# A change to a kernel

A Trainium2 kernel in raw Bass. Each change is traced through the code before it is run; then its result is given, and at the end why.

## The inputs

From the reference program:

~~~python
kernel_name = 'mk_gnn_preln_d2_gnn_r32_90ce99'
~~~

The reference program's inputs, by name, type and shape:

~~~text
x: float32 [3125, 128]
src: int32 [53125]
dst: int32 [53125]
edge_attr_64: float32 [53125, 64]
edge_weight: float32 [53125]
L0_gnn_W_lin: float32 [128, 128]
L0_gnn_b_lin: float32 [128]
L0_gnn_W_edge: float32 [64, 128]
L0_gnn_b_edge: float32 [128]
L1_gnn_W1: float32 [128, 128]
L1_gnn_b1: float32 [128]
L1_gnn_W2: float32 [128, 128]
L1_gnn_b2: float32 [128]
~~~

## The kernel

This version passes the check below. Parts that the changes do not touch are left out, as marked.

~~~python
from contextlib import ExitStack
import concourse.bass as bass
from concourse import mybir
F32 = mybir.dt.float32
BF16 = mybir.dt.bfloat16
I32 = mybir.dt.int32
ALU = mybir.AluOpType
ACT = mybir.ActivationFunctionType
P = 128
BANK = 512
def build_graph_layers(nc, x, src, dst, edge_attr, edge_weight, W_lin, b_lin, W_edge, b_edge,
                       W1, b1, W2, b2, out):
    N, D = x.shape
    E, DE = edge_attr.shape
    T = -(-N // P)
    NP = T * P
    NR = N - (T - 1) * P
    C = -(-E // P)
    ER = E - (C - 1) * P
    K = 4
    PL = C // K
    LROW = K * P
    LR = E - (PL - 1) * LROW
    DX = DE + 2
    NB = -(-NP // BANK)
# ... lines 26 to 33 stand in the diff
    UNITS = C // UNIT
    assert C % UNIT == 0 and T % 2 == 1
    table = nc.dram_tensor("node_table", [NP, D], F32, kind="Internal").ap()
    records = nc.dram_tensor("records", [T * P * TC, REC], F32, kind="Internal").ap()
    wmat = nc.dram_tensor("wmat", [NP, N], F32, kind="Internal").ap()
    with ExitStack() as ctx:
        def sb(name, shape, dt=F32):
            return ctx.enter_context(nc.sbuf_tensor(name, shape, dt))
        def sem(name):
            return ctx.enter_context(nc.semaphore(name))
        def psum(name, shape, dt=F32):
            return ctx.enter_context(nc.psum_tensor(name, shape, dt))
        x_sb = sb("x_sb", [P, T, D])
        z_sb = sb("z_sb", [P, T, D])
# ... lines 48 to 53 left out
        wslot = arena[:, :].rearrange("p (k n) -> p k n", k=4)
        iota_n = arena[:, 0:NP]
        onehot = arena[:, NP:3 * NP].rearrange("p (k n) -> p k n", k=2)
        arena_b = arena[:, :].bitcast(BF16)
# ... lines 58 to 64 stand in the diff
        last_row = sb("last_row", [P, NR])
        ohd = sb("ohd", [P, 4, P])
        ohs = sb("ohs", [P, 4, P])
        ohw = sb("ohw", [P, 4, P])
        second = sb("second", [P, 2, 2 * P + DX])
        hslot = sb("hslot", [P, 4, D])
        iotaF = sb("iotaF", [P, P])
        iotaD = sb("iotaD", [P, P])
        pcol = sb("pcol", [P, 1])
        ident = sb("ident", [P, P])
# ... lines 75 to 77 left out
        spread = sb("spread", [T, T, P], BF16)
        zeros = sb("zeros", [P, BANK])
        ones_col = sb("ones_col", [P, 1])
        listI = sb("listI", [P, 2, LROW + 1], I32)
        listF = sb("listF", [P, 3, LROW])
        scratch = sb("scratch", [P, 9 * C])
        ti = scratch[:, 0:3 * C].bitcast(I32).rearrange("p (k c) -> p k c", k=3)
        tf = scratch[:, 3 * C:9 * C].rearrange("p (k c) -> p k c", k=6)
        parts = [scratch[:, q * (NP // 2):(q + 1) * (NP // 2)].bitcast(BF16) for q in range(2)]
        parts.append(sumT[:, 0:NP // 2].bitcast(BF16))
        shiB = sb("shiB", [P, C], BF16)
        dhiB = sb("dhiB", [P, C], BF16)
        cumB = sb("cumB", [T, C], BF16)
        before = sb("before", [P, C])
        bad = sb("bad", [P, 4])
# ... lines 93 to 99 stand in the diff
        bufI = sb("bufI", [1, T], I32)
        unitF = sb("unitF", [1, T])
        unitI = sb("unitI", [1, T + 1], I32)
        flagI = sb("flagI", [1, 1], I32)
# ... lines 104 to 112 left out
        w2 = sb("w2", [P, D])
        b1s = sb("b1s", [P, D])
        b2s = sb("b2s", [P, D])
        stats = sb("stats", [P, T, 6])
# ... lines 117 to 122 stand in the diff
        coef = sb("coef", [P, 2, T])
        sel = sb("sel", [P, 1])
        acc = psum("acc", [P, 8 * BANK])
        work = [acc[:, (6 + q) * BANK:(7 + q) * BANK] for q in range(2)]
# ... lines 127 to 136 stand in the diff
        hi_ready = sem("hi_ready")
        oh_src_ready = sem("oh_src_ready")
        oh_dst_ready = sem("oh_dst_ready")
        tot_done = sem("tot_done")
# ... lines 141 to 152 left out
        ln_std = sem("ln_std")
        z_ready = sem("z_ready")
# ... lines 155 to 163 left out
        stage_in = [sem(f"stage_in{k}") for k in range(NSTG)]
        scattered = [sem(f"scattered{k}") for k in range(NSTG)]
# ... lines 166 to 174 left out
        parts_ready = sem("parts_ready")
# ... lines 176 to 192 left out
        deg_sqrt = sem("deg_sqrt")
        out_done = sem("out_done")
        dve_chain = sem("dve_chain")
        fast_chain = sem("fast_chain")
# ... lines 197 to 205 stand in the diff
        EDGE_ADDS = (4, 8, 12, 16, 20)
        FROM = 3
        ADD = 1
        PIECES = 6 * 2 * 3
        def pieces_at(j):
            twos = PIECES - (TC - FROM)
            first = max(0, j - FROM) + min(max(0, j - FROM), twos)
# ... lines 213 to 233 left out
        def build_tiles(eng, body):
            for par in range(2):
                body(0, par)
            with eng.Fori(1, T // 2) as tt:
                for par in range(2):
                    body(tt, par)
            body(T // 2, 0)
# ... lines 241 to 263 stand in the diff
            sp.dma_start(we[0:DE, :], W_edge).then_inc(weights_in, 16)
            sp.dma_start(we[DE:DE + 1, :], b_lin.rearrange("(a d) -> a d", a=1)).then_inc(weights_in, 16)
# ... lines 266 to 294 stand in the diff
                        stage_load(n + 1, k)
                def next_units(first, end):
                    with sp.If(first < end):
                        with sp.Fori(first, end) as n:
                            refill(n, range(NSTG))
                def unit(t):
# ... lines 301 to 308 stand in the diff
                def tile_records(t, par):
                    first, end = unit(t), unit(t + 1)
                    with sp.If(first < end):
                        next_units(first, end - 1)
                        held = sp.value_load(heldI[0:1, bass.ds(t, 1)], min_val=1, max_val=NSTG)
# ... lines 314 to 323 left out
                ends = [sp.value_load(tailI[0:1, q:q + 1], min_val=1, max_val=2 * NSTG) for q in range(2)]
                for n in range(2 * NSTG):
                    k = n % NSTG
                    sp.wait_ge(scattered[k], (UNITS - 1 + n // NSTG) * 16 * STG)
# ... lines 328 to 335 left out
                for r in range(2):
                    def load_weights(q, c):
                        k = slot_of(r, c)
                        sp.wait_ge(w_used, q * 4 + (c + 1 + r * T))
# ... lines 340 to 347 stand in the diff
                        sp.wait_ge(chunk_done, 2 * i + k + 1)
                        sp.dma_start(erow[:, k, 0:DE], edge_attr[bass.ds(i * (2 * P) + k * P, P), :]).then_inc(erow_in[k], 16)
                sp.wait_ge(chunk_done, C - 1)
                sp.dma_start(erow[:, 0, 0:DE], edge_attr[(C - 2) * P:(C - 1) * P, :]).then_inc(erow_in[0], 16)
                sp.wait_ge(chunk_done, C)
                sp.dma_start(erow[0:ER, 1, 0:DE], edge_attr[(C - 1) * P:E, :]).then_inc(erow_in[1], 16)
                for r in range(3):
                    sp.wait_ge(z_ready, r + 1)
                    if r:
                        sp.wait_ge(sum_done, (r + 1) * NB)
                    sp.dma_start(table.rearrange("(t p) f -> p t f", p=P), z_sb[:, :, :]).then_inc(table_out, 16)
                    sp.wait_ge(table_out, 16 * (r + 1))
            for g in range(NB):
                sp.wait_ge(rows_done, 2 * NB + g + 1)
                lo, hi = group(g)[0], group(g)[-1] + 1
                if hi == T:
                    sp.dma_start(out[(T - 1) * P:N, :], z_sb[0:NR, T - 1, :]).then_inc(out_done, 16)
                else:
                    sp.dma_start(out[lo * P:hi * P, :].rearrange("(t p) f -> p t f", p=P), z_sb[:, lo:hi, :]).then_inc(out_done, 16)
# ... lines 367 to 406 stand in the diff
                        scatter(k, c, ER if k == NSTG - 1 and c == STG - 1 else P)
            with pool.Else():
                pool.iota(iota_n, [[1, NP]], base=0, channel_multiplier=0,
                          allow_small_or_imprecise_dtypes=True).then_inc(gen_consts, 1)
                pool.memset(erow[:, :, :], 1.0).then_inc(gen_consts, 1)
                for r in range(3):
                    pool.wait_ge(table_out, 16 * (r + 1))
                    with pool.Fori(0, HALF) as i:
                        for k in range(2):
                            pool.wait_ge(idx_ready, 2 * i + k + 1 + r * C)
                            pool.wait_ge(msg_ready, 2 * i + k + 1 + r * C)
                            pool.sem_inc(pool_turn, 1)
                            pool.indirect_dma_start(
                                out=gath[:, k, :], out_offset=None, in_=table[:, :],
# ... lines 421 to 428 stand in the diff
                    act.activation(dstT[0:n, lo:hi], acc[0:n, lo:hi], ACT.Copy).then_inc(sum_copied, 1)
            fast = sorted_fits(act)
            with act.If(fast):
                def weigh(tt, u):
# ... lines 433 to 435 left out
                    act.wait_ge(ohd_ready, tt * (2 * TC) + u + 1)
                    act.activation(ohw[:, s, :], ohs[:, s, :], ACT.Copy,
                                   scale=rec[:, (u // TC) % 2, j, DE + 1:DE + 2]).then_inc(ohw_ready, 1)
                AHEAD = 2
                def take_last(t):
                    act.wait_ge(last_added, t)
                    act.activation(last_row[:, :], work[0][:, 3 * P:3 * P + NR], ACT.Copy).then_inc(last_taken, 1)
                def store_row(tt, par, q):
# ... lines 444 to 446 left out
                    act.dma_start(wmat[bass.ds(tt * (2 * P) + par * P, P), cols], rows[:, par, 1, cols]).then_inc(w_out[par], 16)
                def tile(tt, par):
                    t = tt * 2 + par
                    first = isinstance(tt, int) and tt == 0 and par == 0
                    before_ = (tt, 0) if par else (tt - 1, 1)
                    for j in range(TC):
# ... lines 453 to 463 left out
                        act.wait_ge(built, tt * (2 * TC) + (u + 5))
                        if j == 4 and not first:
                            take_last(tt * 2 + par)
                        if j == TC - 1:
                            act.activation(second[:, par, 0:2 * P], work[j % 2][:, 0:2 * P], ACT.Copy).then_inc(rec_free, 1)
                            act.activation(second[:, par, 2 * P:2 * P + DX], work[j % 2][:, 2 * P:2 * P + DX],
                                           ACT.Copy).then_inc(evac, 1)
                            continue
                        n = nodes_of(j)
# ... lines 473 to 478 stand in the diff
                build_tiles(act, tile)
                for q in range(STORES):
                    store_row(T // 2, 0, q)
# ... lines 482 to 484 left out
                for g, (lo, hi) in enumerate(banks):
                    if g < NB - 1:
                        act.activation(sumT[:, lo:hi], acc[:, lo:hi], ACT.Copy).then_inc(sum_copied, 1)
                    act.wait_ge(edge_t, g + 1)
                    act.activation(edgeT[0:DX, lo:hi], work[g % 2][0:DX, 0:hi - lo], ACT.Copy).then_inc(sum_copied, 1)
                    if g == 1:
                        act.wait_ge(w_out[0], 16 * STORES * (T // 2 + 1))
                        act.sem_inc(w_stored, 1)
                act.wait_ge(sum_copied, 2 * NB - 1)
                act.sem_inc(sum_copied, 1)
# ... lines 495 to 500 left out
            act.activation(std[:, :], std[:, :], ACT.Sqrt).then_inc(ln_std, 1)
            for r in range(2):
                with act.If(fast):
                    def scale_rows(q, c):
                        k, t = slot_of(r, c), q * 4 + c
                        act.wait_ge(w_used, t + (1 + r * T))
                        if r == 0:
                            act.activation(hslot[:, k, :], row_of(x_sb, t), ACT.Relu, bias=coef[:, 1, bass.ds(t, 1)],
                                           scale=coef[:, 0, bass.ds(t, 1)]).then_inc(h_ready, 1)
                        else:
                            act.wait_ge(rows_done, q + (NB + c // 4 + 1))
                            act.activation(hslot[:, k, :], row_of(z_sb, t), ACT.Relu,
                                           scale=dinv[:, bass.ds(t, 1)]).then_inc(h_ready, 1)
                    def row_of(a, t):
                        return a[:, bass.ds(t, 1), :].rearrange("p a f -> p (a f)")
                    if r == 0:
                        act.wait_ge(coef_ready, 1)
                    weight_tiles(act, scale_rows)
# ... lines 519 to 532 stand in the diff
                mm = pe.matmul(tot, pick[:, T - 1 - j:2 * T - 1 - j], oh_src[:, j, :], start=(j == 0), stop=(j == T - 1))
            mm.then_inc(tot_done, 1)
            pe.wait_ge(cum_ready, 1)
            for j in range(T):
                if j >= 4:
                    pe.wait_ge(rank_taken, j - 3)
                o = acc[:, (j % 4) * BANK:(j % 4) * BANK + C]
                pe.matmul(o, triB[:, :], oh_src[:, j, :], start=True, stop=False)
                pe.matmul(o, spread[:, j, :], cumB[:, :], start=False, stop=True).then_inc(rank_done, 1)
            G = 5
# ... lines 543 to 550 stand in the diff
            mm.then_inc(pairs_done, 1)
            pe.wait_ge(pairs_copied, 1)
            for g in range(G):
                mm = pe.matmul(acc[0:T, 4 * BANK:4 * BANK + T], ident[0:G * T, g * T:(g + 1) * T],
                               cnt[0:G * T, g * T:(g + 1) * T], start=(g == 0), stop=(g == G - 1))
            mm.then_inc(count_done, 1)
# ... lines 557 to 560 left out
            pe.matmul(acc[0:1, 6 * BANK + 64:6 * BANK + 65], bad[:, 2:3], ones_col[:, :], start=True, stop=True).then_inc(bad_done, 1)
# ... lines 562 to 565 left out
            def chunk_sums(r):
                n = DX if r == 0 else P
                clear_sums(n, banks)
                with pe.Fori(0, HALF) as i:
                    for k in range(2):
# ... lines 571 to 578 left out
                        for lo, hi in banks:
                            mm = pe.matmul(acc[0:n, lo:hi], lhs, onehot[:, k, lo:hi], start=False, stop=False,
                                           skip_group_check=True)
                        mm.then_inc(chunk_done, 1)
                if r >= 2:
                    for t in range(T):
                        mm = pe.matmul(acc[:, t * P:(t + 1) * P], z_sb[:, t, :], ident[:, :], start=False,
                                       stop=False, skip_group_check=True)
                else:
                    mm = pe.matmul(acc[0:n, NP - P:NP], zeros[:, 0:n], zeros[:, 0:P], start=False, stop=False,
                                   skip_group_check=True)
                mm.then_inc(sum_done, 1)
                pe.wait_ge(sum_done, r * NB + 1)
                pe.sem_inc(sum_done, NB - 1)
            def project(r, g):
                for t in group(g):
                    cols = slice(t * P, (t + 1) * P)
                    mm = pe.matmul(acc[:, cols], sumT[:, cols], (wl, w1, w2)[r][:, :], start=True, stop=(r > 0))
                    if r == 0:
                        mm = pe.matmul(acc[:, cols], edgeT[0:DX, cols], we[0:DX, :], start=False, stop=True)
                mm.then_inc(proj_done, 1)
            fast = sorted_fits(pe)
            with pe.If(fast):
                pe.sem_inc(built, 4)
                pe.sem_inc(row_summed, 2)
                clear_sums(P, banks[:6])
                pe.wait_ge(parts_ready, 1)
# ... lines 606 to 612 left out
                def sum_row_last(t, par):
                    for q in range(3):
                        mm = pe.matmul(work[0][:, 3 * P:3 * P + NR], parts[q][:, bass.ds(t * P, P)],
# ... lines 616 to 618 left out
                def chunk(tt, par, j):
# ... lines 620 to 628 left out
                    for n in pieces[:1]:
                        mm = sum_row(tt * 2 + (par - 1), 1 - par, n)
# ... lines 631 to 660 left out
                def turn_edges(g):
                    if g >= 2:
                        pe.wait_ge(sum_copied, 2 * g - 2)
                    for t in group(g):
                        mm = pe.transpose(work[g % 2][0:DX, (t % 4) * P:(t % 4 + 1) * P], edge_acc[:, t, :], ident[:, :])
                    mm.then_inc(edge_t, 1)
# ... lines 667 to 674 left out
            with pe.Else():
# ... lines 676 to 679 left out
                for t in range(T):
                    mm = pe.matmul(acc[:, 7 * BANK + t:7 * BANK + t + 1], edgeT[0:DX, t * P:(t + 1) * P], sel[0:DX, :],
                                   start=True, stop=True)
                mm.then_inc(deg_done, 1)
# ... lines 684 to 687 left out
            for r in range(1, 3):
                with pe.If(fast):
                    def weigh_tile(q, c):
# ... lines 691 to 694 left out
                        for b, (lo, hi) in enumerate(banks):
                            hi = min(hi, N)
                            first = isinstance(q, int) and t == 0
                            if first:
                                pe.wait_ge(rows_done, (r - 1) * NB + b + 1)
                            mm = pe.matmul(acc[:, lo:hi], hslot[:, k, :], wslot[:, k, lo:hi], start=first,
                                           stop=False, skip_group_check=True)
                            if isinstance(q, int) and t == T - 1:
                                mm.then_inc(sum_done, 1)
                        if not (isinstance(q, int) and t == T - 1):
                            mm.then_inc(w_used, 1)
                        else:
                            pe.wait_ge(sum_done, (r + 2) * NB)
                            pe.sem_inc(w_used, 1)
                    weight_tiles(pe, weigh_tile)
                with pe.Else():
                    pe.wait_ge(rows_done, r * NB)
                    pe.wait_ge(z_ready, r + 1)
# ... lines 713 to 717 left out
        def _(dve):
            def chained(done):
                count = [0]
                def link(ins):
                    count[0] += 1
                    ins.then_inc(done, 1)
                    dve.wait_ge(done, count[0])
                return link
            link, link_fast, link_general = chained(dve_chain), chained(fast_chain), chained(general_chain)
            def wide(col):
                return col.unsqueeze(2).broadcast_to([P, T, D])
# ... lines 729 to 754 stand in the diff
            dve.tensor_copy(shiB[:, :], ti[:, 2, :])
            dve.tensor_copy(dhiB[:, :], listI[:, 0, 0:C])
            dve.tensor_copy(tf[:, S_HI, :], ti[:, 2, :]).then_inc(hi_ready, 1)
            dve.tensor_copy(tf[:, D_HI, :], listI[:, 0, 0:C]).then_inc(hi_ready, 1)
            dve.wait_ge(hi_ready, 2)
            for j in range(T):
                dve.tensor_scalar(oh_src[:, j, :], shiB[:, :], float(j), None, ALU.is_equal).then_inc(oh_src_ready, 1)
            dve.wait_ge(pool_consts, 6)
            dve.tensor_scalar(ti[:, 0, :], ti[:, 0, :], P - 1, None, ALU.bitwise_and)
            dve.tensor_scalar(ti[:, 1, :], ti[:, 1, :], P - 1, None, ALU.bitwise_and)
            dve.tensor_tensor(tf[:, D_LO, :], tf[:, S_HI, :], tf[:, D_HI, :], ALU.is_equal)
            dve.tensor_scalar(tf[:, WR, :], tf[:, S_HI, :], -1.0 / P, T / P, ALU.mult, ALU.add)
            link(dve.scalar_tensor_tensor(out=tf[:, S_HI, :], in0=tf[:, D_HI, :], scalar=float(P * TC), in1=tf[:, S_HI, :],
                                          op0=ALU.mult, op1=ALU.add))
# ... lines 769 to 775 stand in the diff
            link(last)
            tot = acc[0:T, 7 * BANK:7 * BANK + C]
            dve.wait_ge(tot_done, 1)
            link(dve.tensor_copy(tf[0:T, POS, :], tot))
# ... lines 780 to 784 left out
            dve.tensor_copy(cumB[:, :], ti[0:T, 2, :]).then_inc(cum_ready, 1)
            for j in range(T):
                dve.wait_ge(rank_done, j + 1)
                if j >= 2:
                    dve.wait_ge(rank_taken, j - 1)
# ... lines 790 to 798 stand in the diff
            dve.tensor_scalar(listI[:, 0, 0:C], ti[:, 2, :], P - 1, None, ALU.bitwise_and)
            link(dve.tensor_scalar(listI[:, 1, 0:C], ti[:, 2, :], P, None, ALU.bitwise_and))
            dve.tensor_copy(tf[:, WR, :], listI[:, 0, 0:C])
            link(dve.tensor_copy(tf[:, POS, :], listI[:, 1, 0:C]))
            link(dve.scalar_tensor_tensor(out=tf[:, S_HI, :], in0=tf[:, WR, :], scalar=float(TC), in1=tf[:, S_HI, :],
# ... lines 804 to 815 stand in the diff
            dve.tensor_reduce(rowsum[:, :], acc[0:T, 4 * BANK:4 * BANK + T], mybir.AxisListType.X, ALU.add).then_inc(rowsum_ready, 1)
            link(dve.scalar_tensor_tensor(out=cnt[0:T, 0:T], in0=ident[0:T, 0:T], scalar=-float(P),
                                          in1=acc[0:T, 4 * BANK:4 * BANK + T], op0=ALU.mult, op1=ALU.add))
            link(dve.tensor_reduce(bad[0:T, 1:2], cnt[0:T, 0:T], mybir.AxisListType.X, ALU.max))
            link(dve.tensor_scalar(bad[0:T, 1:2], bad[0:T, 1:2], -float(P), 0.0, ALU.add, ALU.max))
            link(dve.tensor_tensor(bad[:, 2:3], bad[:, 0:1], bad[:, 1:2], ALU.add))
            dve.wait_ge(cum_done, 1)
            ends = acc[0:1, 6 * BANK:6 * BANK + T]
# ... lines 824 to 834 stand in the diff
                                          op0=ALU.mult, op1=ALU.add))
            dve.tensor_scalar(heldI[:, :], heldI[:, :], NSTG, 1, ALU.add, ALU.max)
            link(dve.tensor_scalar(unitF[:, 0:1], unitI[:, T - 3:T - 2], float(UNITS - 2), None, ALU.is_gt))
            link(dve.tensor_tensor(bad[0:1, 2:3], bad[0:1, 2:3], unitF[:, 0:1], ALU.add))
# ... lines 839 to 857 stand in the diff
                dve.tensor_copy(slotF[:, k, :], metaP[:, :, bass.ds(2 * i + k, 1)].rearrange("p f a -> p (f a)")).then_inc(ew_ready, 1)
            def one_hot(k):
                dve.tensor_scalar(onehot[:, k, :], iota_n, slotF[:, k, 0:1], None, ALU.is_equal).then_inc(oh_ready, 1)
            def weigh_rows(r):
                with dve.Fori(0, HALF) as i:
                    for k in range(2):
# ... lines 864 to 866 left out
                        dve.tensor_copy(slotI[:, k, :], metaP[:, 1, bass.ds(2 * i + k, 1)]).then_inc(idx_ready, 1)
# ... lines 868 to 870 left out
                        dve.tensor_scalar(msg[:, k, :], gath[:, k, :], ones_col[:, :] if r == 0 else slotF[:, k, 2:3],
                                          None, ALU.mult).then_inc(msg_ready, 1)
            fast = sorted_fits(dve)
# ... lines 874 to 885 stand in the diff
                    par, j, s = (u // TC) % 2, u % TC, u % 4
                    r = rec[:, par, j, :]
                    if j == 0:
                        dve.wait_ge(rec_in[par], tt * 16 + (16 + 16 * (u // (2 * TC))))
                    dve.wait_ge(built, tt * (2 * TC) + (u + 1))
                    dve.tensor_scalar(ohd[:, s, :], iotaD[:, :], r[:, DE + 3:DE + 4], None, ALU.is_equal)
                    ins = dve.tensor_scalar(ohs[:, s, :], iotaF[:, :], r[:, DE + 2:DE + 3], None, ALU.is_equal)
                    if j in WEIGHED:
                        ins = dve.tensor_scalar(ohw[:, s, :], iotaF[:, :], r[:, DE + 2:DE + 3], r[:, DE + 1:DE + 2],
                                                ALU.is_equal, ALU.mult)
                    ins.then_inc(ohd_ready, 1)
                AHEAD = 3
                def tile(tt, par):
                    t = tt * 2 + par
                    for j in range(TC):
                        u = par * TC + j
                        first = isinstance(tt, int) and tt == 0 and par == 0
# ... lines 903 to 910 left out
                def add_second(t, par):
                    dve.wait_ge(evac, t * TC + TC)
                    at = rows[:, par, :, bass.ds(t * P, P)]
                    dve.tensor_tensor(at, at, second[:, par, 0:2 * P].rearrange("p (m n) -> p m n", m=2),
                                      ALU.add).then_inc(row_ready, 1)
                    at = edge_acc[:, bass.ds(t, 1), :].rearrange("p a f -> p (a f)")
                    dve.wait_ge(edge_added, t + 2)
                    dve.tensor_tensor(at, at, second[:, par, 2 * P:2 * P + DX], ALU.add).then_inc(second_added, 1)
                def add_edges(t, par, q):
# ... lines 920 to 922 left out
                    ins = dve.tensor_tensor(edge_acc[:, part, :], edge_acc[:, part, :], edge_row[:, par, part, :], ALU.add)
                    if q == len(EDGE_ADDS) - 1:
                        ins.then_inc(edge_added, 1)
                def add_last(t):
                    dve.wait_ge(last_taken, t + 1)
                    dve.tensor_tensor(sumT[:, 6 * BANK:N], sumT[:, 6 * BANK:N], last_row[:, :],
                                      ALU.add).then_inc(last_added, 1)
# ... lines 930 to 938 left out
            with dve.Else():
                dve.sem_inc(chunk_done, 2)
# ... lines 941 to 948 left out
                dve.sem_inc(msg_ready, 2)
# ... lines 950 to 1025 left out
~~~

## The check

Each version is built for the chip and then run in the instruction-level simulator with its race detector on. The run must end, and the outputs must be finite and agree with the reference within bounds. A version can fail by a data race, a semaphore race, a deadlock, NaN or inf, wrong values, a read of memory that it has not written, or a refusal by the build. The simulator fills memory that was never written with NaN and refuses most reads of bytes that still belong to an earlier tile.

## Change 1, to the kernel above

~~~diff
--- before.py
+++ after.py
@@ -26,8 +26,10 @@
     EPS = 1e-5
     assert C % K == 0 and PL <= P and D == P and DX <= P
     TC = T + 1
-    MX = 6
-    REC = DE + MX
+    MX = 5
+    REC = DE + 4
+    ROW = DE + MX
+    LEAD = (PL - 1) // 16 * 16
     STG = 4
     NSTG = 4
     UNIT = STG * NSTG
@@ -58,7 +60,7 @@
         oh_src = arena_b[:, 0:T * C].rearrange("p (j c) -> p j c", j=T)
         oh_dst = arena_b[:, T * C:2 * T * C]
         rec = sb("rec", [P, 2, TC, REC])
-        stage = sb("stage", [P, NSTG, STG, REC])
+        stage = sb("stage", [P, NSTG, STG, ROW])
         metaX = sb("metaX", [P, C, MX])
         metaP = sb("metaP", [P, 3, C])
         edge_acc = sb("edge_acc", [P, T, DX])
@@ -93,7 +95,6 @@
         cnt = sb("cnt", [P, 5 * T])
         rowsum = sb("rowsum", [T, 1])
         upto = sb("upto", [T, T])
-        wholeI = sb("wholeI", [1, 1], I32)
         heldI = sb("heldI", [1, T], I32)
         tailI = sb("tailI", [1, 2], I32)
         bufF = sb("bufF", [1, T])
@@ -117,6 +118,7 @@
         mv = sb("mv", [P, T, 2])
         std = sb("std", [P, T])
         rstd = sb("rstd", [P, T])
+        shift = sb("shift", [P, T])
         deg = sb("deg", [P, T])
         degpos = sb("degpos", [P, T])
         dinv = sb("dinv", [P, T])
@@ -127,10 +129,22 @@
         x_in = sem("x_in")
         lists_in = sem("lists_in")
         weights_in = sem("weights_in")
+        next_in = sem("next_in")
+        edge_w_in = sem("edge_w_in")
+        list_pads = sem("list_pads")
+        rec_zero = sem("rec_zero")
         pads_set = sem("pads_set")
+        pos_ready = sem("pos_ready")
+        meta_kept = sem("meta_kept")
+        edge_w_t = sem("edge_w_t")
+        first_part = sem("first_part")
+        rest_ready = sem("rest_ready")
+        second_part = sem("second_part")
+        ln_shift = sem("ln_shift")
+        ident_set = sem("ident_set")
         pool_consts = sem("pool_consts")
         consts = sem("consts")
-        zeros_out = [sem(f"zeros_out{k}") for k in range(2)]
+        zeros_out = sem("zeros_out")
         bias_sum = sem("bias_sum")
         lists_f = sem("lists_f")
         lists_t = sem("lists_t")
@@ -197,9 +211,8 @@
         general_chain = sem("general_chain")
         pool_turn = sem("pool_turn")
         HALF = C // 2
-        ZT = T // 2 + 1
         FIRST = 1
-        ZL = T - 1 - FIRST * NSTG
+        PIECE = 5
         WEIGHED = range(2, TC, 3)
         BY_ACT = TC - len(WEIGHED)
         STORES = 4
@@ -241,23 +254,21 @@
         @block.sync
         def _(sp):
             full = (PL - 1) * LROW
-            sp.wait_ge(pads_set, 3)
-            for f, a in ((1, dst), (0, src)):
-                sp.dma_start(listI[0:PL - 1, f, 0:LROW], a[0:full].rearrange("(p n) -> p n", n=LROW)).then_inc(lists_in, 16)
-                sp.dma_start(listI[PL - 1:PL, f, 0:LR], a[full:E].rearrange("(p n) -> p n", p=1)).then_inc(lists_in, 16)
+            def load_rows(to, a, done):
+                sp.dma_start(to[0:LEAD, 0:LROW], a[0:LEAD * LROW].rearrange("(p n) -> p n", n=LROW)).then_inc(done, 16)
+                sp.dma_start(to[LEAD:PL - 1, 0:LROW],
+                             a[LEAD * LROW:full].rearrange("(p n) -> p n", n=LROW)).then_inc(done, 16)
+                sp.dma_start(to[PL - 1:PL, 0:LR], a[full:E].rearrange("(p n) -> p n", p=1)).then_inc(done, 16)
+            sp.wait_ge(list_pads, 3)
+            load_rows(listI[:, 0, :], src, lists_in)
+            load_rows(listI[:, 1, :], dst, lists_in)
+            load_rows(listF[:, 2, :], edge_weight, edge_w_in)
             sp.dma_start(listI[0:PL - 1, 1, LROW:LROW + 1],
                          dst[LROW:full + 1:LROW].rearrange("(p n) -> p n", n=1),
-                         allow_slow_non_contiguous=True).then_inc(lists_in, 16)
-            sp.dma_start(listF[0:PL - 1, 2, :], edge_weight[0:full].rearrange("(p n) -> p n", n=LROW)).then_inc(lists_in, 16)
-            sp.dma_start(listF[PL - 1:PL, 2, 0:LR], edge_weight[full:E].rearrange("(p n) -> p n", p=1)).then_inc(lists_in, 16)
+                         allow_slow_non_contiguous=True).then_inc(next_in, 16)
             sp.dma_start(x_sb[:, 0:T - 1, :], x[0:(T - 1) * P, :].rearrange("(t p) f -> p t f", p=P)).then_inc(x_in, 16)
-            sp.wait_ge(pads_set, 6)
+            sp.wait_ge(pads_set, 2)
             sp.dma_start(x_sb[0:NR, T - 1, :], x[(T - 1) * P:N, :]).then_inc(x_in, 16)
-            def zero_records(first, end):
-                for t in range(first, end):
-                    sp.dma_start(records[t * P * TC:(t + 1) * P * TC, :].rearrange("(p j) r -> p j r", p=P),
-                                 rec[:, 1, :, :]).then_inc(zeros_out[t >= ZT], 16)
-            zero_records(0, ZL)
             sp.dma_start(wl[:, :], W_lin).then_inc(weights_in, 16)
             sp.dma_start(w1[:, :], W1).then_inc(weights_in, 16)
             sp.dma_start(w2[:, :], W2).then_inc(weights_in, 16)
@@ -266,29 +277,34 @@
             sp.dma_start(be[DE:DE + 1, :], b_edge.rearrange("(a d) -> a d", a=1)).then_inc(weights_in, 16)
             sp.dma_start(b1s[:, :], b1.rearrange("(a d) -> a d", a=1).broadcast_to([P, D])).then_inc(weights_in, 16)
             sp.dma_start(b2s[:, :], b2.rearrange("(a d) -> a d", a=1).broadcast_to([P, D])).then_inc(weights_in, 16)
+            def stage_edges(unit, k):
+                row = unit * (UNIT * P) + k * (STG * P)
+                sp.dma_start(stage[:, k, :, 0:DE],
+                             edge_attr[bass.ds(row, STG * P), :].rearrange("(c p) f -> p c f", p=P)).then_inc(stage_in[k], 16)
+            def stage_meta(unit, k):
+                sp.dma_start(stage[:, k, :, DE:ROW],
+                             metaX[:, bass.ds(unit * UNIT + k * STG, STG), :]).then_inc(stage_in[k], 16)
+            for k in range(NSTG):
+                stage_edges(0, k)
+            sp.wait_ge(pos_ready, 1)
+            for k in range(NSTG):
+                stage_meta(0, k)
+            for n in range(FIRST):
+                for k in range(NSTG):
+                    sp.wait_ge(scattered[k], (n + 1) * 16 * STG)
+                    stage_edges(n + 1, k)
+                    stage_meta(n + 1, k)
             fast = sorted_fits(sp)
             with sp.If(fast):
                 def stage_load(unit, k, last=False):
-                    row = unit * (UNIT * P) + k * (STG * P)
                     if last:
                         at = (C - STG) * P
                         sp.dma_start(stage[:, k, 0:STG - 1, 0:DE],
                                      edge_attr[at:(C - 1) * P, :].rearrange("(c p) f -> p c f", p=P)).then_inc(stage_in[k], 16)
                         sp.dma_start(stage[0:ER, k, STG - 1, 0:DE], edge_attr[(C - 1) * P:E, :]).then_inc(stage_in[k], 16)
                     else:
-                        sp.dma_start(stage[:, k, :, 0:DE],
-                                     edge_attr[bass.ds(row, STG * P), :].rearrange("(c p) f -> p c f", p=P)).then_inc(stage_in[k], 16)
-                    sp.dma_start(stage[:, k, :, DE:REC],
-                                 metaX[:, bass.ds(unit * UNIT + k * STG, STG), :]).then_inc(stage_in[k], 16)
-                for k in range(NSTG):
-                    stage_load(0, k)
-                zero_records(ZL, ZL + 1)
-                for n in range(FIRST):
-                    for k in range(NSTG):
-                        sp.wait_ge(scattered[k], (n + 1) * 16 * STG)
-                        stage_load(n + 1, k)
-                        z = ZL + 1 + n * NSTG + k
-                        zero_records(z, z + 1)
+                        stage_edges(unit, k)
+                    stage_meta(unit, k)
                 def refill(n, ks):
                     for k in ks:
                         sp.wait_ge(scattered[k], n * (16 * STG) + 16 * STG)
@@ -301,8 +317,7 @@
                     return sp.value_load(unitI[0:1, bass.ds(t, 1)], min_val=0, max_val=UNITS - 2)
                 def load_records(t, par):
                     if par:
-                        for z, n in zip(zeros_out, (ZT, T - ZT)):
-                            sp.wait_ge(z, 16 * n)
+                        sp.wait_ge(zeros_out, 16 * T)
                     sp.wait_ge(rec_free, t + 1)
                     at = records[bass.ds(t * (P * TC), P * TC), :].rearrange("(p j) r -> p j r", p=P)
                     sp.dma_start(rec[:, par, :, :], at).then_inc(rec_in[par], 16)
@@ -340,8 +355,9 @@
                         sp.dma_start(wslot[:, k, 0:N], wmat[bass.ds(q * (4 * P) + c * P, P), :]).then_inc(w_in[k], 16)
                     weight_tiles(sp, load_weights)
             with sp.Else():
-                for z, n in zip(zeros_out, (ZT, ZL - ZT)):
-                    sp.wait_ge(z, 16 * n)
+                sp.wait_ge(zeros_out, 16 * T)
+                for k in range(NSTG):
+                    sp.wait_ge(stage_in[k], 32 * (FIRST + 1))
                 sp.wait_ge(gen_consts, 2)
                 with sp.Fori(0, HALF - 1) as i:
                     for k in range(2):
@@ -367,40 +383,40 @@
             sp.wait_ge(out_done, 16 * NB)
         @block.gpsimd
         def _(pool):
-            pool.memset(listI[:, 0, :], -1).then_inc(pads_set, 1)
-            pool.memset(listI[:, 1, :], N - 1).then_inc(pads_set, 1)
-            pool.memset(listF[:, 2, :], 0.0).then_inc(pads_set, 1)
+            tail = LEAD // 32 * 32
+            pool.memset(listI[tail:P, 0, LR:LROW + 1], -1).then_inc(list_pads, 1)
+            pool.memset(listI[tail:P, 1, LR:LROW + 1], N - 1).then_inc(list_pads, 1)
+            pool.memset(listF[tail:P, 2, LR:LROW], 0.0).then_inc(list_pads, 1)
+            pool.wait_ge(list_pads, 3)
             pool.iota(iotaF[:, :], [[1, P]], base=0, channel_multiplier=0,
                       allow_small_or_imprecise_dtypes=True).then_inc(pool_consts, 1)
             pool.iota(pcol[:, :], [[0, 1]], base=0, channel_multiplier=1,
                       allow_small_or_imprecise_dtypes=True).then_inc(pool_consts, 1)
-            pool.memset(rec[:, 1, :, :], 0.0).then_inc(pads_set, 1)
+            pool.memset(rec[:, 1, :, :], 0.0).then_inc(rec_zero, 1)
             pool.memset(x_sb[:, T - 1, :], 0.0).then_inc(pads_set, 1)
             pool.memset(we[:, :], 0.0).then_inc(pads_set, 1)
+            pool.memset(ones_col[:, :], 1.0).then_inc(pool_consts, 1)
             pool.memset(zeros[:, :], 0.0).then_inc(pool_consts, 1)
-            pool.memset(ones_col[:, :], 1.0).then_inc(pool_consts, 1)
-            pool.memset(metaX[:, :, :], 1.0).then_inc(pool_consts, 1)
+            pool.memset(metaX[:, :, 0], 1.0).then_inc(pool_consts, 1)
             pool.memset(edge_acc[:, :, :], 0.0).then_inc(pool_consts, 1)
+            def scatter(k, c, n=P):
+                pool.indirect_dma_start(
+                    out=records[:, :], out_offset=bass.IndirectOffsetOnAxis(
+                        ap=stage[0:n, k, c, REC:ROW].bitcast(I32), axis=0),
+                    in_=stage[0:n, k, c, 0:REC], in_offset=None).then_inc(scattered[k], 16)
+            pool.wait_ge(zeros_out, 16 * T)
+            for k in range(NSTG):
+                pool.wait_ge(stage_in[k], 32)
+                for c in range(STG):
+                    scatter(k, c)
             fast = sorted_fits(pool)
             with pool.If(fast):
-                def scatter(k, c, n=P):
-                    pool.indirect_dma_start(
-                        out=records[:, :], out_offset=bass.IndirectOffsetOnAxis(
-                            ap=stage[0:n, k, c, DE + 4:DE + 5].bitcast(I32), axis=0),
-                        in_=stage[0:n, k, c, :], in_offset=None).then_inc(scattered[k], 16)
-                def scatter_units(first, end):
-                    with pool.Fori(first, end) as n:
-                        for k in range(NSTG):
-                            pool.wait_ge(stage_in[k], n * 32 + 32)
-                            pool.sem_inc(pool_turn, 1)
-                            for c in range(STG):
-                                scatter(k, c)
-                pool.wait_ge(zeros_out[0], 16 * ZT)
-                early = pool.value_load(wholeI[0:1, 0:1], min_val=0, max_val=UNITS - 2)
-                with pool.If(0 < early):
-                    scatter_units(0, early)
-                pool.wait_ge(zeros_out[1], 16 * (T - ZT))
-                scatter_units(early, UNITS - 1)
+                with pool.Fori(1, UNITS - 1) as n:
+                    for k in range(NSTG):
+                        pool.wait_ge(stage_in[k], n * 32 + 32)
+                        pool.sem_inc(pool_turn, 1)
+                        for c in range(STG):
+                            scatter(k, c)
                 for k in range(NSTG):
                     pool.wait_ge(stage_in[k], UNITS * 32 + (16 if k == NSTG - 1 else 0))
                     for c in range(STG):
@@ -421,8 +437,26 @@
                                 in_offset=bass.IndirectOffsetOnAxis(ap=slotI[:, k, :], axis=0)).then_inc(gath_in[k], 16)
         @block.scalar
         def _(act):
+            act.wait_ge(rec_zero, 1)
+            for t in range(T):
+                act.dma_start(records[t * P * TC:(t + 1) * P * TC, :].rearrange("(p j) r -> p j r", p=P),
+                              rec[:, 1, :, :]).then_inc(zeros_out, 16)
+            def keep_list(f):
+                act.activation(metaP[:, f, :].rearrange("p (l k) -> p l k", k=K),
+                               acc[:, (4 + f) * BANK:(4 + f) * BANK + K * PL].rearrange("p (k l) -> p l k", k=K), ACT.Copy)
+            act.wait_ge(lists_t, 1)
+            for f in range(2):
+                keep_list(f)
+            act.wait_ge(edge_w_t, 1)
+            act.activation(metaP[:, 2, :].rearrange("p (l k) -> p l k", k=K),
+                           acc[:, 6 * BANK:6 * BANK + K * PL].rearrange("p (k l) -> p l k", k=K),
+                           ACT.Copy).then_inc(meta_kept, 1)
             act.wait_ge(ln_var, 1)
             act.activation(std[:, :], std[:, :], ACT.Sqrt).then_inc(ln_std, 1)
+            act.wait_ge(ln_shift, 1)
+            for t in range(T):
+                ins = act.activation(z_sb[:, t, :], x_sb[:, t, :], ACT.Relu, bias=shift[:, t:t + 1], scale=rstd[:, t:t + 1])
+            ins.then_inc(z_ready, 1)
             def copy_sums(r, dstT, n):
                 for b, (lo, hi) in enumerate(banks):
                     act.wait_ge(sum_done, r * NB + b + 1)
@@ -473,6 +507,15 @@
                         act.activation(rows[:, par, :, j * P:j * P + n],
                                        work[j % 2][:, 0:2 * P].rearrange("p (m n) -> p m n", m=2)[:, :, 0:n], ACT.Copy)
                         act.activation(edge_row[:, par, j, :], work[j % 2][:, 2 * P:2 * P + DX], ACT.Copy).then_inc(evac, 1)
+                rows_z = z_sb[:, :, :].rearrange("p t f -> p (t f)")
+                act.wait_ge(z_ready, 1)
+                for q in range(PIECE):
+                    at = slice(q * NP // PIECE, (q + 1) * NP // PIECE)
+                    act.activation(parts[0][:, at], rows_z[:, at], ACT.Copy).then_inc(first_part, 1)
+                for q in range(PIECE):
+                    at = slice(q * NP // PIECE, (q + 1) * NP // PIECE)
+                    act.wait_ge(rest_ready, q + 1)
+                    act.activation(parts[1][:, at], rows_z[:, at], ACT.Copy).then_inc(second_part, 1)
                 act.sem_inc(rec_free, 2)
                 for u in range(AHEAD):
                     weigh(0, u)
@@ -519,14 +562,19 @@
                 copy_sums(2 + r, sumT, P)
         @block.tensor
         def _(pe):
+            def turn_list(f):
+                for k in range(K):
+                    mm = pe.transpose(acc[:, (4 + f) * BANK + k * PL:(4 + f) * BANK + (k + 1) * PL],
+                                      listF[0:PL, f, k * P:(k + 1) * P], ident[0:PL, 0:PL])
+                return mm
+            pe.wait_ge(ident_set, 1)
+            pe.wait_ge(lists_f, 2)
+            turn_list(0)
+            turn_list(1).then_inc(lists_t, 1)
+            pe.wait_ge(edge_w_in, 16 * 3)
+            turn_list(2).then_inc(edge_w_t, 1)
             pe.wait_ge(consts, 1)
             pe.wait_ge(pool_consts, 6)
-            pe.wait_ge(lists_f, 2)
-            for f in range(3):
-                for k in range(K):
-                    mm = pe.transpose(acc[:, f * BANK + k * PL:f * BANK + (k + 1) * PL],
-                                      listF[0:PL, f, k * P:(k + 1) * P], ident[0:PL, 0:PL])
-            mm.then_inc(lists_t, 1)
             tot = acc[0:T, 7 * BANK:7 * BANK + C]
             for j in range(T):
                 pe.wait_ge(oh_src_ready, j + 1)
@@ -543,8 +591,9 @@
             pairs = acc[0:G * T, 5 * BANK:5 * BANK + G * T].rearrange("p (c j) -> p c j", c=G)
             src_by_chunk = oh_src.rearrange("p j c -> p c j")
             pe.wait_ge(oh_dst_ready, 1)
+            pe.wait_ge(meta_kept, 1)
             for q in range(C // G):
-                pe.matmul(pairs, oh_dst[:, q * (G * T):(q + 1) * (G * T)], src_by_chunk[:, q * G:(q + 1) * G, :],
+                pe.matmul(pairs, oh_dst[:, q * G * T:(q + 1) * G * T], src_by_chunk[:, q * G:(q + 1) * G, :],
                           start=(q == 0), stop=False, skip_group_check=True)
             mm = pe.matmul(pairs[0:T, 0, :], oh_dst[:, (C - 1) * T:C * T], src_by_chunk[:, C - 1, :],
                            start=False, stop=True, skip_group_check=True)
@@ -729,26 +778,23 @@
             def variances():
                 dve.tensor_scalar(std[:, :], mv[:, :, 1], EPS, None, ALU.add).then_inc(ln_var, 1)
             dve.wait_ge(pool_consts, 2)
-            dve.tensor_scalar(ident[:, :], iotaF[:, :], pcol[:, :], None, ALU.is_equal)
+            dve.tensor_scalar(ident[:, :], iotaF[:, :], pcol[:, :], None, ALU.is_equal).then_inc(ident_set, 1)
             dve.tensor_scalar(identB[:, :], iotaF[:, :], pcol[:, :], None, ALU.is_equal)
             dve.tensor_scalar(triB[:, :], iotaF[:, :], pcol[:, :], None, ALU.is_gt)
             dve.tensor_scalar(pick[:, :], iotaF[:, 0:2 * T - 1], float(T - 1), None, ALU.is_equal)
-            dve.tensor_scalar(spread[:, :, :], iotaF[0:T, 0:T].unsqueeze(2).broadcast_to([T, T, P]), pcol[0:T, :], None,
-                              ALU.is_equal)
             dve.tensor_scalar(upto[:, :], iotaF[0:T, 0:T], pcol[0:T, :], None, ALU.is_ge)
             dve.tensor_scalar(sel[:, :], pcol[:, :], float(DE + 1), None, ALU.is_equal)
-            dve.tensor_scalar(iotaD[:, :], iotaF[:, :], 1.0, None, ALU.add).then_inc(consts, 1)
-            dve.wait_ge(lists_in, 16 * 7)
+            dve.tensor_scalar(iotaD[:, :], iotaF[:, :], 1.0, None, ALU.add)
+            dve.wait_ge(lists_in, 16 * 6)
             for f in range(2):
                 dve.tensor_copy(listF[:, f, :], listI[:, f, 0:LROW]).then_inc(lists_f, 1)
+            dve.tensor_scalar(spread[:, :, :], iotaF[0:T, 0:T].unsqueeze(2).broadcast_to([T, T, P]), pcol[0:T, :], None,
+                              ALU.is_equal).then_inc(consts, 1)
             dve.wait_ge(lists_t, 1)
-            for f in range(3):
-                last = dve.tensor_copy(metaP[:, f, :].rearrange("p (l k) -> p l k", k=K),
-                                       acc[:, f * BANK:f * BANK + K * PL].rearrange("p (k l) -> p l k", k=K))
-            link(last)
             S_HI, D_HI, WR, POS, S_LO, D_LO = range(6)
             for f in range(2):
-                last = dve.tensor_copy(ti[:, f, :], metaP[:, f, :])
+                last = dve.tensor_copy(ti[:, f, :].rearrange("p (l k) -> p l k", k=K),
+                                       acc[:, (4 + f) * BANK:(4 + f) * BANK + K * PL].rearrange("p (k l) -> p l k", k=K))
             link(last)
             dve.tensor_scalar(ti[:, 2, :], ti[:, 0, :], 7, None, ALU.arith_shift_right)
             link(dve.tensor_scalar(listI[:, 0, 0:C], ti[:, 1, :], 7, None, ALU.arith_shift_right))
@@ -769,7 +815,9 @@
             dve.tensor_tensor(tf[:, D_LO, :], tf[:, D_LO, :], tf[:, WR, :], ALU.mult)
             dve.tensor_scalar(metaX[:, :, 3], ti[:, 1, :], 1.0, None, ALU.add)
             dve.tensor_copy(metaX[:, :, 2], ti[:, 0, :])
-            link(dve.tensor_copy(metaX[:, :, 1], metaP[:, 2, :]))
+            dve.wait_ge(edge_w_t, 1)
+            link(dve.tensor_copy(metaX[:, :, 1].rearrange("p (l k) -> p l k", k=K),
+                                 acc[:, 6 * BANK:6 * BANK + K * PL].rearrange("p (k l) -> p l k", k=K)))
             earlier = [before[:, :], tf[:, S_LO, :]]
             for e in earlier:
                 last = dve.memset(e, 0.0)
@@ -790,9 +838,6 @@
                 last = dve.copy_predicated(earlier[j % 2], oh_src[:, j, :].bitcast(mybir.dt.uint16),
                                            acc[:, (j % 4) * BANK:(j % 4) * BANK + C])
                 last.then_inc(rank_taken, 1)
-                last = dve.tensor_scalar(oh_dst.rearrange("p (c t) -> p c t", t=T)[:, :, j], dhiB[:, :], float(j), None,
-                                         ALU.is_equal)
-            last.then_inc(oh_dst_ready, 1)
             dve.wait_ge(rank_taken, T)
             link(dve.tensor_tensor(before[:, :], before[:, :], tf[:, S_LO, :], ALU.add))
             link(dve.tensor_copy(ti[:, 2, :], before[:, :]))
@@ -804,12 +849,29 @@
                                           op0=ALU.mult, op1=ALU.add))
             link(dve.tensor_tensor(tf[:, POS, :], tf[:, POS, :], tf[:, D_LO, :], ALU.mult))
             link(dve.tensor_tensor(tf[:, POS, :], tf[:, POS, :], tf[:, S_HI, :], ALU.add))
-            link(dve.tensor_copy(metaX[:, :, 4].bitcast(I32), tf[:, POS, :]))
+            dve.tensor_copy(metaX[:, :, 4].bitcast(I32), tf[:, POS, :]).then_inc(pos_ready, 1)
+            dst_by_chunk = oh_dst.rearrange("p (c t) -> p c t", t=T)
+            for j in range(T):
+                last = dve.tensor_scalar(dst_by_chunk[:, :, j], dhiB[:, :], float(j), None, ALU.is_equal)
+            last.then_inc(oh_dst_ready, 1)
             G = 5
             link(dve.memset(bad[:, :], 0.0))
             link(dve.tensor_tensor(listF[0:PL, 0, 0:LROW - 1], listF[0:PL, 1, 0:LROW - 1], listF[0:PL, 1, 1:LROW], ALU.is_gt))
             link(dve.tensor_reduce(bad[0:PL, 0:1], listF[0:PL, 0, 0:LROW - 1], mybir.AxisListType.X, ALU.add))
+            dve.wait_ge(next_in, 16)
             link(dve.tensor_tensor(bad[0:PL - 1, 3:4], listF[0:PL - 1, 1, LROW - 1:LROW], listI[0:PL - 1, 1, LROW:LROW + 1], ALU.is_gt))
+            dve.wait_ge(x_in, 32)
+            for t in range(T):
+                last = dve.bn_stats(stats[:, t, :], x_sb[:, t, :])
+            link(last)
+            for t in range(T):
+                last = dve.bn_aggr(mv[:, t, :], stats[:, t, :])
+            link(last)
+            variances()
+            dve.wait_ge(ln_std, 1)
+            link(dve.reciprocal(rstd[:, :], std[:, :]))
+            dve.scalar_tensor_tensor(out=shift[:, :], in0=mv[:, :, 0], scalar=-1.0, in1=rstd[:, :],
+                                     op0=ALU.mult, op1=ALU.mult).then_inc(ln_shift, 1)
             dve.wait_ge(pairs_done, 1)
             dve.tensor_copy(cnt[0:G * T, :], acc[0:G * T, 5 * BANK:5 * BANK + G * T]).then_inc(pairs_copied, 1)
             dve.wait_ge(count_done, 1)
@@ -824,11 +886,9 @@
             link(dve.memset(unitI[:, :], FIRST))
             dve.tensor_scalar(unitF[:, :], ends, float(UNIT * P - 1), float((FIRST + 2) * UNIT * P - 1), ALU.add, ALU.max)
             link(dve.tensor_scalar(bufF[:, :], ends, float(STG * P - 1), None, ALU.add))
-            dve.tensor_copy(wholeI[:, :], ends[:, ZT - 1:ZT])
             dve.tensor_copy(unitI[:, 1:T + 1], unitF[:, :])
             link(dve.tensor_copy(bufI[:, :], bufF[:, :]))
             dve.tensor_scalar(unitI[:, 1:T + 1], unitI[:, 1:T + 1], (UNIT * P).bit_length() - 1, None, ALU.arith_shift_right)
-            dve.tensor_scalar(wholeI[:, :], wholeI[:, :], (UNIT * P).bit_length() - 1, None, ALU.arith_shift_right)
             link(dve.tensor_scalar(bufI[:, :], bufI[:, :], (STG * P).bit_length() - 1, None, ALU.arith_shift_right))
             dve.tensor_scalar(tailI[:, :], bufI[:, T - 3:T - 1], -(UNITS - 2) * NSTG, 1, ALU.add, ALU.max)
             link(dve.scalar_tensor_tensor(out=heldI[:, :], in0=unitI[:, 1:T + 1], scalar=-float(NSTG), in1=bufI[:, :],
@@ -839,19 +899,6 @@
             dve.tensor_tensor(bad[:, 2:3], bad[:, 2:3], bad[:, 3:4], ALU.add).then_inc(bad_ready, 1)
             dve.wait_ge(bad_done, 1)
             dve.tensor_scalar(flagI[:, :], acc[0:1, 6 * BANK + 64:6 * BANK + 65], 0.0, None, ALU.is_equal).then_inc(flag_ready, 1)
-            dve.wait_ge(x_in, 32)
-            for t in range(T):
-                last = dve.bn_stats(stats[:, t, :], x_sb[:, t, :])
-            link(last)
-            for t in range(T):
-                last = dve.bn_aggr(mv[:, t, :], stats[:, t, :])
-            link(last)
-            variances()
-            dve.wait_ge(ln_std, 1)
-            link(dve.reciprocal(rstd[:, :], std[:, :]))
-            link(dve.tensor_tensor(z_sb[:, :, :], x_sb[:, :, :], wide(mv[:, :, 0]), ALU.subtract))
-            link(dve.tensor_tensor(z_sb[:, :, :], z_sb[:, :, :], wide(rstd[:, :]), ALU.mult))
-            dve.tensor_scalar(z_sb[:, :, :], z_sb[:, :, :], 0.0, None, ALU.max).then_inc(z_ready, 1)
             dve.wait_ge(weights_in, 16 * 8)
             dve.tensor_tensor(we[DE:DE + 1, :], we[DE:DE + 1, :], be[DE:DE + 1, :], ALU.add).then_inc(bias_sum, 1)
             def take_slots(n, i, k):
@@ -874,12 +921,16 @@
             with dve.If(fast):
                 dve.memset(sumT[:, 6 * BANK:NP], 0.0)
                 dve.memset(wslot[:, :, N:NP], 0.0)
-                dve.wait_ge(z_ready, 1)
                 rowsF = z_sb[:, :, :].rearrange("p t f -> p (t f)")
-                for q in range(2):
-                    link_fast(dve.tensor_copy(parts[q], rowsF))
-                    link_fast(dve.tensor_tensor(rowsF, rowsF, parts[q], ALU.subtract))
-                dve.tensor_copy(parts[2], rowsF).then_inc(parts_ready, 1)
+                for q in range(PIECE):
+                    at = slice(q * NP // PIECE, (q + 1) * NP // PIECE)
+                    dve.wait_ge(first_part, q + 1)
+                    dve.tensor_tensor(rowsF[:, at], rowsF[:, at], parts[0][:, at], ALU.subtract).then_inc(rest_ready, 1)
+                for q in range(PIECE):
+                    at = slice(q * NP // PIECE, (q + 1) * NP // PIECE)
+                    dve.wait_ge(second_part, q + 1)
+                    last = dve.tensor_tensor(parts[2][:, at], rowsF[:, at], parts[1][:, at], ALU.subtract)
+                last.then_inc(parts_ready, 1)
                 dve.sem_inc(edge_added, 2)
                 dve.sem_inc(last_added, 1)
                 def one_hots(tt, u):
~~~

### Trace

**1.** Hunks in order.
- Constants: MX 6→5, REC = DE+4, new ROW = DE+5, new LEAD. `stage` gets ROW columns; `wholeI` goes; `shift` comes.
- Semaphores: about a dozen added; `zeros_out` becomes one.
- SP: list loads split at LEAD, `next_in` and `edge_w_in` added, record zeroing removed. Units 0 and 1 are staged before the flag.
- Else (SP): waits on `zeros_out` and `stage_in`.
- Pool: pad memsets only from `tail`; metaX column 0 only; unit 0 scattered before the flag.
- ACT: zeroes records, copies `metaP`, computes `z_sb`, writes `parts[0]` and `parts[1]`.
- PE: list transposes move to banks 4, 5, 6.
- DVE: `ti` and metaX column 1 come from PSUM, oh_dst is built later, layer norm moves earlier, the split runs in 5 pieces.

**2.** Sizes. `sumT[:, 6 * BANK:N]` is the last tile alone, so T = 25, NP = 3200, TC = 26. C is a multiple of 16, at most 512, equals 1 mod 5 from the pairs loop, and 9C must hold NP. That leaves C = 416 or 496, so PL = 104 or 124, LEAD = 96 or 112, and tail = 96 in both. The middle list DMA has 7 or 11 rows, never zero. Memsets start at partition 96, a quadrant start.

**3.** List pads. Row PL-1 needs columns LR to the end; tail 96 ≤ PL-1, so it is covered. Rows 96..PL-2 are memset and then loaded, after `sp.wait_ge(list_pads, 3)`. Does anything read what is no longer filled? `dve.tensor_copy(listF[:, f, :], listI[:, f, 0:LROW])` spans 128 partitions, so rows PL..127, columns 0:LR, are read though never written. The source is int32, so its fill bits convert to a finite float. The transposes take only `listF[0:PL, ...]`, and the order test uses `0:PL`. Those values reach nothing; a small risk remains if any unwritten read is refused by itself.

**4.** List counts. `lists_in` gets 3 DMAs for src and 3 for dst: 96, matching `16 * 6`. `edge_w_in` gets 48, matching `16 * 3`. Column 512 of dst is written by the `next_in` DMA; DVE writes `listI[:, 1, 0:C]` with C ≤ 496, so there is no overlap, and the read waits for `next_in` 16. `pads_set` gets two increments (x_sb, we), matching the wait for 2. `pool_consts` gets iotaF, pcol, ones_col, zeros, metaX, edge_acc: 6.

**5.** Record layout. A row is DE edge values, 1.0, weight, src_lo, dst_lo+1; readers use DE+1, DE+2 and DE+3, all below REC. The offset is `stage[0:n, k, c, REC:ROW]`, column DE+4, where metaX column 4 lands. metaX columns 1 to 4 are all written by DVE and column 0 by Pool. DVE had waited `pool_consts` 6 before `pos_ready`, so SP's wait on `pos_ready` covers both writers.

**6.** Zeroing. ACT waits `rec_zero`, then issues 25 DMAs: 400 = 16·T. Pool waits 400 before its first scatter, so no zero write follows a scatter. The load into `rec[:, 1]` waits 400 itself; the load into `rec[:, 0]` follows `scattered`, which implies it.

**7.** Stage counts.
- Unit 0: edges plus meta gives 32 on each `stage_in[k]`; Pool waits 32 and issues four scatters, giving 64.
- Unit 1: SP waits 64, then issues two more DMAs, giving 64 on `stage_in[k]`. Pool's loop at n=1 waits 64.
- `refill` at n=1 waits 128 before loading unit 2, which is Pool's four scatters of n=1.
- Last unit: UNITS·32, plus 16 for the split load on k=3. The count fits.

In the Else branch SP waits 64 = 32·(FIRST+1), both units. The Trainium skill's DMA page warns that only the full increment means landed data; each wait here is the full count, and the next increments are issued only after `scattered`.

**8.** Deadlock. Pool needs zeros_out (ACT, which needs only rec_zero), then pos_ready through SP. DVE up to pos_ready needs lists, PE transposes and PE ranks. PE needs `ident_set`, `lists_f`, `edge_w_in` and `consts`; `consts` is now raised by `spread`, before DVE waits `lists_t`. ACT needs `lists_t`, `edge_w_t`, then `ln_var`; DVE raises `ln_var` after x_in 32, issued before SP's `pos_ready` wait. PE waits `meta_kept`, which ACT raises without needing PE's later work. No cycle.

**9.** PSUM. C ≤ 496 columns fit each of banks 4, 5, 6. Ranks use 0 to 3 and tot uses 7. `pairs` overwrites bank 5 after `oh_dst_ready` and `meta_kept`, so after both readers. The bank 4 and 6 writes come later in PE order. But ACT's `keep_list` and DVE's `ti` copy both start on bank 4 at `lists_t` 1, and both engines read bank 6 after `edge_w_t`. Is that a conflict? The Trainium skill's PSUM page says two engines reading one bank and quadrant together raise PSUM_COLLISION on silicon. No byte is written, so a detector of conflicting accesses has nothing unordered to report; one that counts read against read would fail here. This stays open, the largest risk.

**10.** metaP in the general path is read by DVE after `bad_done`, which follows PE's `meta_kept` wait. Closed.

**11.** Layer norm. `shift` = -mean·rstd and `ACT.Relu` with scale rstd and bias shift gives relu((x-mean)·rstd). rstd is linked before `ln_shift`. The padded rows are zero with mean 0, so they stay 0. `z_ready` still reaches 1, now from ACT.

**12.** Split. 3200/5 = 640. For q=0: ACT writes parts[0][0:640], DVE subtracts at first_part 1, ACT copies at rest_ready 1, DVE writes parts[2][0:640] at second_part 1; q=4 ends at 3200. `parts[0]` and `parts[1]` lie in scratch, whose DVE users precede the flag. `parts[2]` lies in sumT columns 0:1600, away from the memset from 3072. `rec_free` is raised only after ACT has issued its copies, which depend on no record. Closed.

**13.** oh_dst. It is now built after positions from `dhiB`, a separate tensor; PE's wait for `oh_dst_ready` covers all 25 writes. The order test overwrites listF[0] after `lists_t`. Closed.

**14.** Weighing. No certain fault appears. The riskiest new access is the paired ACT and DVE read of banks 4 to 6; its later overwrites are closed by PE's waits for `oh_dst_ready` and `meta_kept`, while the read-read overlap itself is unordered. The second risk is the unwritten int32 rows of step 3, which stay out of every result. A pass is the likelier outcome; a bank conflict is the main alternative.

Verdict before the run: it passes the check (chance of passing: 66 in 100).

### Result

The version read memory that it had not written, or went out of bounds.

~~~text
RuntimeError: Attempt to read data for sbuf tensor listI (id: 32) accessed memory that's partially uninitialized
~~~

## Trying a fix

Step 3 found this as its small risk: `listI` in the message is the tensor whose rows PL..127, columns 0:LR, the full-height `tensor_copy` reads unwritten. Copying `0:PL` removes that read; every printed reader of `listF` already stops there.

~~~diff
--- before.py
+++ after.py
@@ -788,5 +788,5 @@
             dve.wait_ge(lists_in, 16 * 6)
             for f in range(2):
-                dve.tensor_copy(listF[:, f, :], listI[:, f, 0:LROW]).then_inc(lists_f, 1)
+                dve.tensor_copy(listF[0:PL, f, :], listI[0:PL, f, 0:LROW]).then_inc(lists_f, 1)
             dve.tensor_scalar(spread[:, :, :], iotaF[0:T, 0:T].unsqueeze(2).broadcast_to([T, T, P]), pcol[0:T, :], None,
                               ALU.is_equal).then_inc(consts, 1)
~~~

Rows 0 to PL-2 are filled by the two block loads, and row PL-1 by its own load up to LR and by the pad memset beyond. The copy now reads only those bytes, and its increments of `lists_f` stay two. No space or count changes. The remaining risk lies in what the early stop hid: the overlapping ACT and DVE reads of banks 4 to 6, and the new order of staging and splitting. A pass is likelier. Chance of passing: 77 in 100.

The patched version failed with a data race.

~~~text
PsumBankConflict: PSUM bank conflict (core 0): Activation READ(acc) and the earlier DVE READ(acc) both use PSUM bank 4, partitions 0-31, and nothing orders them: the earlier instruction is DVE instruction #11 and engine Activation is only synchronized with DVE instructions through #9. Two engines may not access one 2048-byte PSUM bank within the same 32-partition quadrant at the same time, reads included and whether or not their bytes overlap (here partitions 0-127 on DVE and 0-127 on Activation): the bank is one single-ported RAM per partition and the hardware does not arbitrate. On trn2 the NEFF runs to completion and NRT reports TRAINIUM_NC_ERROR_TYPE_PSUM_COLLISION (NRT_EXEC_COMPLETED_WITH_ERR, code 1004), a colliding read can return corrupted data and a colliding Activation or DVE write is mostly dropped; measured for every pairing of a PE write, an Activation read or write and a DVE read or write in one block, clean across quadrants and across banks. Order the two with a semaphore wait, or put them on different banks. (neuron-cc's scheduler fences such pairs, in a pass concours
~~~

### A second try, on top of the first

The first fault is gone, and another that it hid now shows. The message, cut at its end, reports an unordered ACT read and DVE read of bank 4. After `lists_t` reaches 1, ACT runs `keep_list` while DVE runs the `ti` copies, both over banks 4 and 5; after `edge_w_t` both read bank 6. Step 9 left this open. The change set it off by giving `metaP` to ACT while DVE reads the same banks itself. A repair by waiting must order all three pairs. DVE raises `pos_ready` after the links that close the `ti` copies and the `metaX` column 1 copy, so one ACT wait on it covers banks 4, 5 and 6. Delaying ACT keeps its copies off the path to `pos_ready`; making DVE wait for them would not.

~~~diff
--- before.py
+++ after.py
@@ -446,4 +446,5 @@
                                acc[:, (4 + f) * BANK:(4 + f) * BANK + K * PL].rearrange("p (k l) -> p l k", k=K), ACT.Copy)
             act.wait_ge(lists_t, 1)
+            act.wait_ge(pos_ready, 1)
             for f in range(2):
                 keep_list(f)
~~~

With the wait, every DVE read of banks 4 to 6 precedes the ACT reads, and `meta_kept` still holds PE's later writes back. No cycle appears: up to `pos_ready` DVE needs only PE's transposes, totals and ranks, all before PE waits for `meta_kept`, and its wait for `ln_std` comes later. `pos_ready` stays at one increment with two waiters. The remaining risk is a further fault in the staging, the early scatters or the five-piece split, none of which the runs are shown to have reached. Chance of passing: 77 in 100.

The patched version passed the check.

The run confirms that the wait orders the bank reads; the patched version was not run on a chip. It adds more order than needed: the list copies now wait through the ranking, giving up that overlap. A semaphore raised after the `ti` link and again after the `metaX` column 1 link would be tighter. "DVE needs only PE's transposes, totals and ranks" is false: it also waits for `lists_in` and `pool_consts`. "every DVE read of banks 4 to 6 precedes the ACT reads" is too wide: only the reads of the lists and edge weights do. A later read such as the copy into `cnt` from bank 5 follows the ACT reads, ordered by `meta_kept` and `pairs_done`.

## Why change 1 failed

The check fails a `tensor_copy` that reads unwritten memory. Before the change, `pool.memset(listI[:, 0, :], -1)` and `pool.memset(listI[:, 1, :], N - 1)` filled every row. Only the checker objects here, since the unwritten values reach no result.

The second rule is the chip's: two engines need an order on one PSUM bank and quadrant, even to read. Before, DVE alone copied the lists and weights out, from banks 0 to 2, and filled `ti` from `metaP` in SBUF.

The trace in hindsight. Step 3 found the exact read, then set it aside with "its fill bits convert to a finite float" and "Those values reach nothing". That tested for a harmful value, whereas the check lists a read of unwritten memory as a failure by itself. The narrowed memset, the DMAs ending at PL and the 128-row copy were enough to settle it before the run.

Step 9 found the second fault and named the chip's rule, but left it open with "a detector of conflicting accesses has nothing unordered to report". The first try's run shows that the detector does count a read against a read. With the rule in hand and no wait between ACT and DVE, the fault on the chip could have been settled before the run; the printed list of the check does not name bank conflicts, so that the check reports it was shown only by that run.

Step 14 therefore forecast a pass over two certain faults, and ranked the one that stops the run first as the second risk. The first run ended before it could report the bank conflict.

To carry over. When a full memset is narrowed to the padding, compare the written rows and columns with every later read's full extent: under this check an unwritten element can fail at the read, even if its value is never used. When a PSUM copy moves to another engine, order it against every other engine's access to that bank and quadrant, reads included.
